# A change to a kernel

A Trainium2 kernel in raw Bass. Each change is traced through the code before it is run; then its result is given, and at the end why.

## The inputs

From the reference program:

~~~python
kernel_name = 'mk_early_fusion_embed_d1_tok_img768_r4_8f1197'
~~~

The reference program's inputs, by name, type and shape:

~~~text
x: float32 [16, 3, 64, 64]
x_txt: int32 [16, 512]
itok_BS_0_15: int32 [16, 512]
itok_BS_0_3: int32 [16, 512]
itok_BS_0_9999: int32 [16, 512]
itok_BS_0_2047: int32 [16, 512]
fside_BS_age_tau: float32 [16, 512]
fside_BS_delays_tau: float32 [16, 512]
L0_tok_W: float32 [192, 768]
L0_tok_b: float32 [192]
L0_txt_word_table: float32 [8000, 192]
L0_txt_modalities_table: float32 [16, 192]
L0_txt_seg_table: float32 [4, 192]
L0_txt_npi_table: float32 [2500, 192]
L0_txt_posi_table: float32 [512, 192]
L0_txt_age_w: float32 [1, 191]
L0_txt_age_b: float32 [191]
L0_txt_age_w0: float32 [1, 1]
L0_txt_age_b0: float32 [1]
L0_txt_delay_w: float32 [1, 191]
L0_txt_delay_b: float32 [191]
L0_txt_delay_w0: float32 [1, 1]
L0_txt_delay_b0: float32 [1]
L0_txt_ln_gamma: float32 [192]
L0_txt_ln_beta: float32 [192]
L0_attn_w_qkv: float32 [576, 192]
L0_attn_w_proj: float32 [192, 192]
L0_attn_b_proj: float32 [192]
L0_ffn_phi: float32 [192, 64, 1]
L0_ffn_scale: float32 [1]
L0_ffn_w1: float32 [64, 192, 768]
L0_ffn_b1: float32 [64, 768]
L0_ffn_w2: float32 [64, 768, 192]
L0_ffn_b2: float32 [64, 192]
~~~

## The kernel

This version passes the check below. Parts that the changes do not touch are left out, as marked.

~~~python
from contextlib import ExitStack
import numpy as np
import concourse.bass as bass
from concourse import mybir
F32 = mybir.dt.float32
I32 = mybir.dt.int32
U32 = mybir.dt.uint32
ALU = mybir.AluOpType
ACT = mybir.ActivationFunctionType
AX = mybir.AxisListType
RMAX = bass.bass_isa.ReduceOp.max
P = 128
B, S, H = 16, 512, 192
NI = 16
N = S + NI
M = 64
PAD = (M - N % M) % M
NP = N + PAD
L = NP // M
NH, D = 12, H // 12
PAIRS = NH // 2
TT = S // P
NT = B * TT
K2 = H // 2
HW = 2 * M
EV = HW + D
ITERS = 6
NE, F = 64, 768
FC = F // P
# ... lines 30 to 34 left out
    ident = np.eye(P, dtype=np.float32)
# ... lines 36 to 50 left out
        self.eng, self.sem, self.base, self.n = eng, sem, 0, 0
# ... lines 52 to 54 left out
    def wait(self, back=0):
        self.eng.wait_ge(self.sem, self.base + (self.n - back))
    def link(self, ins):
        self(ins)
        self.wait()
# ... lines 60 to 62 left out
    def leave(self, turns, what):
        assert self.n == self.per, f"{what}: {self.n} in a turn, {self.per} given"
        self.base, self.n = self.start + self.per * turns, 0
ONE, DMA = 1, 16
def give(eng, ones, transfers, *slots):
    for s in ones + [s for x in slots for s in (*x.full_sem.values(), *x.free_sem.values())]:
        eng.sem_inc(s, ONE)
    for s in transfers:
        eng.sem_inc(s, DMA)
class Slots:
    def __init__(self, sem, name, products):
        self.uses, self.at = {}, {}
# ... lines 75 to 79 left out
    def turn(self, product, i):
        slot, k = self.at[product]
        return i * self.uses[slot] + k
    def claim(self, eng, product, i):
        eng.wait_ge(self.free_sem[self.at[product][0]], ONE + self.turn(product, i))
    def full(self, product):
        return self.full_sem[self.at[product][0]]
    def free(self, product):
        return self.free_sem[self.at[product][0]]
    def wait_full(self, eng, product, i):
        eng.wait_ge(self.full(product), ONE + self.turn(product, i) + 1)
    def wait_free(self, eng, product, i):
        eng.wait_ge(self.free(product), ONE + self.turn(product, i) + 1)
def spread(ap, parts):
    return bass.AP(tensor=ap.tensor, offset=ap.offset, ap=[[0, parts]] + [list(x) for x in ap.ap])
# ... lines 95 to 103 left out
def build(nc, t, probe=None):
    with ExitStack() as ctx:
        def sb(name, shape, dt=F32, where=ctx):
            return where.enter_context(nc.sbuf_tensor(name, shape, dt))
        def sem(name):
            return ctx.enter_context(nc.semaphore(name))
# ... lines 110 to 112 left out
        c.ident = c.const[:, C_ID:C_ID + P]
# ... lines 114 to 116 left out
        c.h_img = sb("h_img", [NI, B, H])
# ... lines 118 to 128 left out
        c.x_dram = nc.dram_tensor("attn2_rows", (B, P, PAIRS, HW), F32, kind="Internal").ap()
        c.pair_dram = nc.dram_tensor("modal_seg_table", (MODAL * SEG, H), F32, kind="Internal").ap()
        with ExitStack() as three:
            c.E = sb("E", [P, B, PAIRS, M], where=three)
            c.rows = sb("rows", [P, B, PAIRS], where=three)
# ... lines 134 to 169 left out
def setup(nc, c, t, sb, sem):
# ... lines 171 to 192 left out
    stats = sb("stats_i", [NI, B, 6])
    mv = sb("mv_i", [NI, B, 2])
    rstd = sb("rstd_i", [NI, B])
    hn_img = sb("hn_img", [NI, B, H])
# ... lines 197 to 200 left out
    ps = c.psum
    with nc.Block() as block:
# ... lines 203 to 320 left out
        def _(v):
# ... lines 322 to 327 left out
            for k in range(6):
                v.wait_ge(pe, 7 + k)
                part, lo = k // 2, 96 * (k % 2)
# ... lines 331 to 337 left out
                for r0, r1, off in runs:
                    src = ps[0:K2, k % 2, 0:H].rearrange("p (e r) -> p e r", e=2)[:, :, r0 - lo:r1 - lo]
                    dst = c.wT[:, :, r0 + off:r1 + off]
                    ins = nc.vector.tensor_copy(dst, src)
# ... lines 342 to 377 left out
            for k in range(2):
                for j in range(2):
                    ch(nc.vector.tensor_tensor(c.phin[:, k, NE * j:NE * j + NE], phi[:, k, :], y[0:K2, :], ALU.mult))
            mark("embed")
            for g in range(4):
                v.wait_ge(pe, 33 + g)
# ... lines 384 to 425 stand in the diff
    q0 = sb("q0", [P, 2, N])
    k1 = sb("k1", [P, NP])
    k2 = sb("k2", [P, NP])
    v = sb("v", [P, TT + 1, H])
# ... lines 430 to 440 stand in the diff
    rstd, rt, ve = sb("rstd", [P, TT]), sb("rt", [P, TT]), sb("ve", [P, TT])
    S = Slots(sem, "lm", LM_PRODUCTS)
    slot = {"A0": 0, "A1": 1, "A2": 2, "A3": 3, "S0": 4, "S1": 6}
    def bank(product):
        return slot[S.at[product][0]]
    cleared = sem("lm_cleared")
# ... lines 447 to 452 stand in the diff
    q_stored = sem("lm_q_stored")
    dve_done, act_done, gp_done = sem("lm_dve"), sem("lm_act"), sem("lm_gp")
    ps = c.psum
    with nc.Block() as block:
        @block.gpsimd
        def _(gp):
            nc.gpsimd.memset(hnT[:], 0.0).then_inc(cleared, 1)
            nc.gpsimd.memset(x2[:], 0.0).then_inc(cleared, 1)
            nc.gpsimd.memset(c.landk[:, :, 0:1, :], 0.0).then_inc(cleared, 1)
            idx_b, spare = sb("idx_b", [P, 4, TT], U32), sb("spare", [P, 1])
            def gathers(b):
                nc.gpsimd.tensor_copy(idx_b[:], c.idx[:, :, bass.ds(b * TT, TT)]).then_inc(gp_done, 1)
                gp.wait_ge(gp_done, b + 1)
# ... lines 466 to 470 left out
                                              ).then_inc(gathered, 16)
            with gp.Fori(0, B) as b:
                gp.wait_ge(emb_in, ONE + b)
                gathers(b)
                gp.wait_ge(gathered, b * (16 * 4 * TT) + 16 * 4 * TT)
# ... lines 476 to 485 stand in the diff
                S.wait_free(sp, "q0a", b)
                sp.dma_start(c.q_dram[b], q0[:]).then_inc(q_stored, 16)
                sp.wait_ge(x2_ready, b + 1)
                sp.dma_start(c.x_dram[b], x2[:]).then_inc(x2_stored, 16)
            with sp.Fori(0, B) as b:
                store(b)
            sp.wait_ge(q_stored, DMA + 16 * B)
            sp.wait_ge(x2_stored, DMA + 16 * B)
        @block.tensor
        def _(te):
            te.wait_ge(cleared, 3)
            def turn(b):
# ... lines 498 to 507 left out
                def rows(product, lo, c0, width):
# ... lines 509 to 512 left out
                    last.then_inc(S.full(product), 1)
# ... lines 514 to 517 left out
                for k, lo in enumerate((0, 128, 192, 320)):
                    for e in range(2):
                        last = nc.tensor.matmul(ps[:, bank("land"), M * k:M * k + M], c.wT[:, e, lo:lo + P], hnl[:, e, :],
                                                start=(e == 0), stop=(e == 1))
                last.then_inc(S.full("land"), 1)
                rows("q1a", 128, 0, HALF)
# ... lines 524 to 535 stand in the diff
                    if k % 2 == 0:
                        S.claim(te, product, b)
                    for e in range(2):
                        last = nc.tensor.matmul(ps[0:rows_n, bank(product), H * (k % 2):H * (k % 2) + H],
                                                hnT[:, e, c0:c0 + rows_n], c.wT[:, e, 448:640],
# ... lines 541 to 546 stand in the diff
                        S.wait_free(te, "k2b", b)
                    if p == 4:
                        S.wait_free(te, "q1b", b)
                    te.wait_ge(exp3, ONE + b * PAIRS + max(p - 1, 0))
                    src = k2 if p < 4 else k1
                    nc.tensor.matmul(ps[:, bank(product), 0:512], ql[:, 2 * p:2 * p + 2, :], src[:, 0:512], start=True, stop=True)
                    nc.tensor.matmul(ps[:, bank(product) + 1, 0:NP - 512], ql[:, 2 * p:2 * p + 2, :], src[:, 512:NP],
                                     start=True, stop=True).then_inc(S.full(product), 1)
                def turn_probs(p):
                    te.wait_ge(exp3, ONE + b * PAIRS + (p + 1))
                    S.claim(te, f"p3T_{p}", b)
# ... lines 558 to 584 stand in the diff
                            j = p % 4
                            last = nc.tensor.matmul(ps[32 * j:32 * j + 32, bank("u"), HW * g:HW * g + HW],
# ... lines 587 to 599 stand in the diff
                nc.tensor.transpose(ps[:, bank("uT"), P:P + M], u[0:M, 1, :], c.ident[0:M, 0:M]).then_inc(S.full("uT"), 1)
            with te.Fori(0, B) as b:
                turn(b)
        @block.scalar
        def _(sc):
# ... lines 605 to 618 stand in the diff
                    S.wait_full(sc, f"hnT{k}", b)
# ... lines 620 to 625 stand in the diff
                S.wait_full(sc, "land", b)
                copy(land[:], ps[:, bank("land"), 0:4 * M].rearrange("p (k m) -> p k m", k=4), 1.0 / L
                     ).then_inc(S.free("land"), 1)
                sc.wait_ge(q_stored, DMA + b * 16)
                for part, half in (("q1a", 0), ("q1b", 1)):
                    S.wait_full(sc, part, b)
                    copy(k1[:, HALF * half:HALF * half + HALF], ps[:, bank(part), 0:HALF]).then_inc(act_done, 1)
                    if half == 0:
                        copy(q0[:, 1, 0:HALF - PAD], ps[:, bank(part), PAD:HALF]).then_inc(S.free(part), 1)
                    else:
                        copy(q0[:, 1, HALF - PAD:N], ps[:, bank(part), 0:HALF]).then_inc(S.free(part), 1)
# ... lines 637 to 665 stand in the diff
            def angles(b):
                for k in range(TT):
                    for j in range(2):
                        ch(nc.vector.scalar_tensor_tensor(turns[:, k, j, :], c.turns_w[:, j, :],
                                                          c.tau[:, j, bass.ds(b * TT + k, 1)], c.turns_b[:, j, :], ALU.mult, ALU.add)) \
                            if (k, j) != (TT - 1, 1) else \
                            nc.vector.scalar_tensor_tensor(turns[:, k, j, :], c.turns_w[:, j, :],
                                                           c.tau[:, j, bass.ds(b * TT + k, 1)], c.turns_b[:, j, :],
                                                           ALU.mult, ALU.add).then_inc(turned, 1)
            def fractions(b):
                ve_.wait_ge(rounded, b + 1)
                ve_.wait_ge(turned, b + 1)
# ... lines 678 to 742 stand in the diff
                ch.link(nc.vector.reciprocal(small[:, 5, :], small[:, 4, :]))
                S.wait_full(ve_, "uT", b)
                uT = ps[:, bank("uT"), 0:H].rearrange("p (k e d) -> p k e d", e=2, d=D)
                at = c.V[:, bass.ds(b, 1), :, :].rearrange("p b k d -> p (b k) d")
# ... lines 747 to 764 stand in the diff
                                      ).then_inc(S.free(f"p3T_{p}"), 1)
# ... lines 766 to 777 stand in the diff
def pseudo_inverse(nc, c, sb, sem):
    peak = sb("peak", [P, 2])
    peak_all = sb("peak_all", [P, 2])
    inv_c = sb("inv_c", [P, 2])
# ... lines 782 to 786 left out
    x2 = sb("x2_in", [P, STREAMS, 3, HW])
# ... lines 788 to 795 left out
    with nc.Block() as block:
        @block.sync
        def _(sp):
            give(sp, [*p1, *r_in, *v_in], [])
            with sp.Fori(0, turns) as i:
                for s in streams:
                    sp.wait_ge(p1[s], ONE + i * PI_V)
                    g = s % 2
                    src = c.x_dram[bass.ds(i * 2 + s // 2, 1), :, 3 * g:3 * g + 3, :].rearrange("b p k m -> (b p) k m")
                    sp.dma_start(x2[:, s], src).then_inc(x2_in, 16)
        @block.gpsimd
        def _(gp):
# ... lines 808 to 814 left out
            with gp.Fori(0, turns) as i:
                ch.enter(i, PI_GP)
                for s in streams:
# ... lines 818 to 820 left out
                    for half in range(2):
                        r0 = M * half
                        src = c.E[r0:r0 + M, bx, 3 * g:3 * g + 3, :].rearrange("p b k m -> p (b k) m")
                        ch.link(nc.gpsimd.tensor_tensor(start[r0:r0 + M, s, :, r0:r0 + M], src,
                                                        inv_c[r0:r0 + M, 1:2].unsqueeze(2).to_broadcast([M, 3, M]), ALU.mult))
                    src = c.V[:, bx, 3 * g:3 * g + 3, :].rearrange("p b k d -> p (b k) d")
                    ch.link(nc.gpsimd.tensor_copy(start[:, s, :, HW:EV], src))
                    for half in range(2):
                        r0 = M * half
                        at = start[r0:r0 + M, s, :, r0:r0 + M]
# ... lines 831 to 834 left out
        def _(te):
            te.wait_ge(cleared, 2)
            def turn(i):
                for k in range(ITERS):
                    for s in streams:
                        if k == 0:
                            te.wait_ge(prep, i * PI_GP + 5 * (s + 1))
                        te.wait_ge(v_in[s], ONE + i * PI_V + k)
                        x = start if k == 0 else ev
                        for p in range(3):
                            last = nc.tensor.matmul(a[s][:, p, :], x[:, s, p, 0:HW], x[:, s, p, :], start=True, stop=True)
                        last.then_inc(p1[s], 1)
                    for s in streams:
                        te.wait_ge(r_in[s], ONE + i * ITERS + (k + 1))
                        lo = 0 if k < ITERS - 1 else HW
                        for p in range(3):
                            last = nc.tensor.matmul(bb[s][:, p, lo:EV], q[:, s, p, 0:HW], r[:, s, p, lo:EV], start=True, stop=True)
                        last.then_inc(p2[s], 1)
                te.wait_ge(x2_in, i * (16 * STREAMS) + 16 * STREAMS)
                for s in streams:
                    te.wait_ge(v_in[s], ONE + i * PI_V + ITERS)
                    for p in range(3):
                        last = nc.tensor.matmul(a[s][:, p, HW:EV], x2[:, s, p, :], ev[:, s, p, HW:EV], start=True, stop=True)
                    last.then_inc(p1[s], 1)
# ... lines 859 to 862 left out
            def turn(i):
                for k in range(ITERS):
                    for s in streams:
                        sc.wait_ge(p1[s], ONE + i * PI_V + (k + 1))
                        nc.scalar.activation(q[:, s], a[s], ACT.Copy).then_inc(q_in[s], 1)
                    if k < ITERS - 1:
                        for s in streams:
                            sc.wait_ge(p2[s], i * ITERS + (k + 1))
                            nc.scalar.activation(ev[:, s, :, 0:HW], bb[s][:, :, 0:HW], ACT.Copy, scale=0.25).then_inc(e_in[s], 1)
# ... lines 872 to 913 left out
TILES = TT + 1
def attention(nc, c, sb, sem):
# ... lines 916 to 925 left out
    stats, mv = sb("stats", [P, TILES, 6]), sb("mv", [P, TILES, 2])
# ... lines 927 to 932 left out
    rt = sb("rt", [P, TILES, 2 * NE])
# ... lines 934 to 939 left out
    F_ = Slots(sem, "at", AT_FRONT)
    R_ = Slots(sem, "at", AT_TAIL)
    banks = {"S0": 0, "I": 0, "S1": 2, "O": 2, "T": 4, "R0": 6, "R1": 7}
    ps = c.psum
# ... lines 944 to 949 left out
    shifted, exp_in = sem("at_shifted"), sem("at_exp_in")
# ... lines 951 to 955 left out
    tiles = [(P, NI + P * k) for k in range(TT)] + [(NI, 0)]
    with nc.Block() as block:
# ... lines 958 to 976 left out
        def _(gp):
# ... lines 978 to 982 left out
            def keys(b):
# ... lines 984 to 987 left out
                gp.wait_ge(kl_in, b + 1)
            def values(b):
                gp.wait_ge(F_.full("outB"), ONE + b)
                for half in range(2):
                    r0 = M * half
                    src = c.V[r0:r0 + M, bass.ds(b, 1), :, :].rearrange("p b k d -> p (b k) d")
                    ins = nc.gpsimd.tensor_copy(zb[r0:r0 + M, :, D * half:D * half + D], src)
                    if half:
                        ins.then_inc(zb_in, 1)
                        gp.wait_ge(zb_in, b + 1)
# ... lines 998 to 1005 stand in the diff
            keys(0)
            values(0)
            keys(1)
            with gp.Fori(0, B - 2) as b:
# ... lines 1010 to 1018 left out
        def _(te):
            te.wait_ge(cleared, 9)
            def scores(k, b):
                c0, n = chunks[k]
                if k == 1:
                    te.wait_ge(F_.free("outB"), ONE + b)
                if k == 0:
                    te.wait_ge(q_in, b * 16 + 16)
                    te.wait_ge(kl_in, b + 1)
                    te.wait_ge(F_.free("out_img"), ONE + b)
                te.wait_ge(shifted, ONE + b * TILES + max(k - 1, 0))
                out = two(f"scores{k}")
                klf = kl[:].rearrange("p h m -> p (h m)")
                nc.tensor.matmul(out[0:n, 0:512], qb[:, 0, c0:c0 + n], klf[:, 0:512], start=True, stop=True)
                nc.tensor.matmul(out[0:n, 512:768], qb[:, 1, c0:c0 + n], klf[:, 512:768], start=True, stop=True
                                 ).then_inc(F_.full(f"scores{k}"), 1)
            def probs(k, b):
                c0, n = chunks[k]
# ... lines 1037 to 1056 left out
            def out_img(b):
                te.wait_ge(shifted, ONE + b * TILES + TILES)
                for p in range(PAIRS):
                    j = p % 4
                    for q in range(2):
                        c0 = 2 * NI * (p // 4) + NI * q
# ... lines 1063 to 1099 left out
                    last = nc.tensor.transpose(one("rt")[:, P * k:P * k + P], rT[:, NI + P * k:NI + P * k + P], c.ident)
# ... lines 1101 to 1155 left out
        def _(sc):
            def copy(dst, src, scale=1.0):
                return nc.scalar.activation(dst, src, ACT.Copy, scale=scale)
# ... lines 1159 to 1206 left out
            def turn(b, front_, tail):
# ... lines 1208 to 1238 left out
            turn(B - 1, False, True)
        @block.vector
        def _(ve):
            ch = Chain(ve, dve_done)
            ve.wait_ge(cleared, 9)
            def front(k, b):
# ... lines 1245 to 1256 stand in the diff
                nc.vector.tensor_tensor(o[0:n, NI:N], two(product)[0:n, 0:S], den[0:n, g, :], ALU.mult).then_inc(F_.free(product), 1)
            def out_img(b):
                F_.wait_full(ve, "out_img", b)
                for g, (o, n) in enumerate(((oA, P), (oB, M))):
                    ch(nc.vector.reciprocal(rden_img[0:n, NI * g:NI * g + NI], two("out_img")[0:n, 2 * NI * g + NI:2 * NI * g + 2 * NI]))
                ch.wait()
                for g, (o, n) in enumerate(((oA, P), (oB, M))):
                    ins = nc.vector.tensor_tensor(o[0:n, 0:NI], two("out_img")[0:n, 2 * NI * g:2 * NI * g + NI],
                                                  rden_img[0:n, NI * g:NI * g + NI], ALU.mult)
                ins.then_inc(F_.free("out_img"), 1)
            def tail0(b):
                R_.wait_full(ve, "proj0", b)
                h = c.h_img[:, bass.ds(b, 1), :].rearrange("p a h -> p (a h)")
                ve.wait_ge(h_in, ONE + b)
                nc.vector.tensor_tensor(hw[0:NI, TT, :], one("proj0")[0:NI, 0:H], h, ALU.add).then_inc(R_.free("proj0"), 1)
                for j in range(2):
                    R_.wait_full(ve, f"proj{1 + j}", b)
                    h = c.h[:, bass.ds(b * TT + 2 * j, 2), :]
# ... lines 1275 to 1282 stand in the diff
                ch.wait()
                nc.vector.tensor_copy(t1[:, 0:1], stats[:, 0, 0:1])
                for k in range(TILES):
                    n = tiles[k][0]
                    ch(nc.vector.bn_aggr(mv[0:n, k, :], stats[0:n, k, :]))
                ch.wait()
            def norms(b):
# ... lines 1290 to 1292 left out
                nc.vector.scalar_tensor_tensor(shift[:], mv[:, :, 0], -1.0, rn[:], ALU.mult, ALU.mult).then_inc(normed, 1)
# ... lines 1294 to 1306 left out
            def tail4(b):
# ... lines 1308 to 1310 left out
                at = c.rsum[:, bass.ds(b, 1), :].rearrange("p b k -> p (b k)")
                ch(nc.vector.reciprocal(at[:, 0:TT], sumC[:, 0:TT]))
                ch(nc.vector.reciprocal(at[0:NI, TT:TILES], sumC[0:NI, TT:TILES]))
            def tail5(b):
# ... lines 1315 to 1317 left out
                src = one("xsT")[0:K2, 0:2 * P].rearrange("p (e n) -> p e n", e=2)[:, :, NE:P]
                nc.vector.tensor_copy(c.xsT[0:K2, :, :, bass.ds(b, 1)].rearrange("p e n b -> p e (n b)"), src).then_inc(R_.free("xsT"), 1)
            def turn(b, front_, tail):
                if front_:
                    front(0, b + 1)
                    front(1, b + 1)
                if tail:
                    tail0(b)
                if front_:
                    front(2, b + 1)
                if tail:
                    statistics(b)
                if front_:
                    front(3, b + 1)
                if tail:
                    norms(b)
                if front_:
                    front(4, b + 1)
                if tail:
                    tail2(b)
                    tail3(b)
                if front_:
                    out(0, b + 1)
                    out_img(b + 1)
                    out(1, b + 1)
                if tail:
                    tail4(b)
                    tail5(b)
# ... lines 1346 to 1351 left out
G = 4
# ... lines 1353 to 1356 left out
    w2 = sb("w2", [P, 2, G, FC, H])
# ... lines 1358 to 1362 left out
    w1_in, w2_in, xg_in, first, gelu, turned, turned_in, second, ys_in, ys_out = ([sem(f"ex_{n}_{u}") for u in range(2)] for n in names)
    ps = c.psum
# ... lines 1365 to 1458 left out
    full, added, stored = sem("co_full"), sem("co_added"), sem("co_stored")
    parts = ((0, 2), (2, 4), (4, 5))
    tiles = [(P, NI + P * k) for k in range(TT)] + [(NI, 0)]
    ps = c.psum
    def bank(u, j):
        return ps[:, 3 * u + j, :]
# ... lines 1465 to 1540 left out
~~~

## The check

Each version is built for the chip and then run in the instruction-level simulator with its race detector on. The run must end, and the outputs must be finite and agree with the reference within bounds. A version can fail by a data race, a semaphore race, a deadlock, NaN or inf, wrong values, a read of memory that it has not written, or a refusal by the build. The simulator fills memory that was never written with NaN and refuses most reads of bytes that still belong to an earlier tile.

## Change 1, to the kernel above

~~~diff
--- before.py
+++ after.py
@@ -384,42 +384,39 @@
                 for j in range(4):
                     ch(nc.vector.tensor_tensor(c.h_img[:, 4 * g + j, :], ps[32 * j:32 * j + NI, g % 2, 0:H], tok_b[:], ALU.add))
             ch.wait()
-            layer_norm(nc, ch, c.h_img, hn_img, stats, mv, rstd, sb("rt_i", [NI, B]), sb("ve_i", [NI, B]), range(B), 1e-5)
+            moments(nc, ch, c.h_img, stats, mv, rstd, sb("rt_i", [NI, B]), sb("ve_i", [NI, B]), B, 1e-5)
+            for k in range(B):
+                ch(nc.vector.tensor_scalar(hn_img[:, k, :], c.h_img[:, k, :], mv[:, k, 0:1], rstd[:, k:k + 1], ALU.subtract, ALU.mult))
             mark("hn_img")
 LOADED = 16 * 27
 SETUP_DVE = dict(qkv=12, proj=14, ids=30, phi_sq=31, pair_rows=34, embed=56, hn_img=132)
-def layer_norm(nc, ch, src, dst, stats, mv, rstd, rt, ve, tiles, eps, ready=None):
-    n = len(tiles)
-    for k in tiles:
+def moments(nc, ch, src, stats, mv, rstd, rt, ve, n, eps):
+    for k in range(n):
         ch(nc.vector.bn_stats(stats[:, k, :], src[:, k, :]))
     ch.wait()
     nc.vector.tensor_copy(rt[:, 0:1], stats[:, 0, 0:1])
-    for k in tiles:
+    for k in range(n):
         ch(nc.vector.bn_aggr(mv[:, k, :], stats[:, k, :]))
     ch.wait()
     ch.link(nc.vector.tensor_scalar(ve[:, 0:n], mv[:, 0:n, 1], eps, None, ALU.add))
     rsqrt(nc, ch, rstd[:, 0:n], rt[:, 0:n], ve[:, 0:n])
-    for k in tiles:
-        ins = nc.vector.tensor_scalar(dst[:, k, :], src[:, k, :], mv[:, k, 0:1], rstd[:, k:k + 1], ALU.subtract, ALU.mult)
-        if ready is None or k != tiles[-1]:
-            ch(ins)
-        else:
-            ins.then_inc(ready, 1)
-    if ready is None:
-        ch.wait()
 HALF = NP // 2
+LM_ATTN2 = {0: "xT0", 1: "xT1", 3: "x0", 5: "x1"}
 LM_PRODUCTS = [("hnT0", "A0"), ("hnT1", "A1"), ("hnT2", "A2"), ("hnT3", "A3"),
                ("k2a", "A0"), ("k2b", "A1"), ("land", "A2"), ("q1a", "A3"), ("q1b", "A0"), ("q0a", "A1"), ("q0b", "A2"),
-               ("sim2", "A3"), ("v01", "A0"), ("v23", "A1"), ("v4", "A2")]
+               ("v01", "A0"), ("v23", "A1"), ("v4", "A2"), ("sim2", "A3")]
 for _p in range(PAIRS):
     LM_PRODUCTS += [(f"sim3_{_p}", f"S{_p % 2}"), (f"p3T_{_p}", "A1" if _p % 2 else "A3"), (f"p3I_{_p}", "A2")]
-LM_PRODUCTS += [("xT0", "A0"), ("xT1", "A1"), ("u", "A2"), ("x0", "A3"), ("x1", "A0"), ("uT", "A1")]
-LM_DVE = 74
+    if _p in LM_ATTN2:
+        LM_PRODUCTS.append((LM_ATTN2[_p], "A0"))
+LM_PRODUCTS += [("u", "A0"), ("uT", "A1")]
+LM_DVE = 70
 def landmarks(nc, c, t, sb, sem):
     got = sb("got", [P, TT, 4, H])
     emb = sb("emb", [P, TT, H])
     turns = sb("turns", [P, TT, 2, H])
     whole = sb("whole", [P, TT, 2, H])
+    hm = sb("hm", [P, TT, H])
     hn = sb("hn", [P, TT, H])
     hnT = sb("hnT", [K2, 2, NP])
     hnl = sb("hnl", [K2, 2, M])
@@ -430,11 +427,11 @@
     land = sb("land", [P, 4, M])
     ql = sb("ql", [P, 12, M])
     w2 = sb("w2", [P, PAIRS, M])
-    e2 = sb("e2", [P, PAIRS, M])
+    e2 = w2
     small = sb("small", [P, 6, PAIRS])
     x2 = sb("x2", [P, PAIRS, HW])
     x2T = sb("x2T", [P, PAIRS, HW])
-    p3 = sb("p3", [P, 2, NP])
+    p3 = sb("p3", [P, 3, NP])
     p3T = sb("p3T", [P, TT + 1, PAIRS, HW])
     u = sb("u", [P, 2, HW])
     stats, mv = sb("stats", [P, TT, 6]), sb("mv", [P, TT, 2])
@@ -447,6 +444,7 @@
     gathered, summed, paired, emb_in = sem("lm_gathered"), sem("lm_summed"), sem("lm_paired"), sem("lm_emb_in")
     turned, rounded, reduced, sined = sem("lm_turned"), sem("lm_rounded"), sem("lm_reduced"), sem("lm_sined")
     hn_ready, img_in, hnT_in = sem("lm_hn_ready"), sem("lm_img_in"), sem("lm_hnT_in")
+    embedded, kept, halfway = sem("lm_embedded"), sem("lm_kept"), sem("lm_halfway")
     hnl_ready, ql_ready = sem("lm_hnl_ready"), sem("lm_ql_ready")
     sub2, exp2, x2_ready, max3, exp3 = sem("lm_sub2"), sem("lm_exp2"), sem("lm_x2_ready"), sem("lm_max3"), sem("lm_exp3")
     x2_stored = sem("lm_x2_stored")
@@ -476,10 +474,15 @@
                 nc.gpsimd.tensor_tensor(got[:, :, 0:2, :], got[:, :, 0:2, :], got[:, :, 2:4, :], ALU.add).then_inc(paired, 1)
                 gp.wait_ge(paired, b + 1)
                 gp.wait_ge(summed, ONE + b)
-                nc.gpsimd.tensor_tensor(emb[:], got[:, :, 0, :], got[:, :, 1, :], ALU.add).then_inc(emb_in, 1)
+                nc.gpsimd.tensor_tensor(emb[:], got[:, :, 0, :], got[:, :, 1, :], ALU.add).then_inc(halfway, 1)
+                gp.wait_ge(sined, b + 1)
+                gp.wait_ge(halfway, 2 * b + 1)
+                nc.gpsimd.tensor_tensor(emb[:], emb[:], whole[:, :, 0, :], ALU.add).then_inc(halfway, 1)
+                gp.wait_ge(halfway, 2 * b + 2)
+                nc.gpsimd.tensor_tensor(emb[:], emb[:], whole[:, :, 1, :], ALU.add).then_inc(emb_in, 1)
         @block.sync
         def _(sp):
-            give(sp, [emb_in, summed, exp3], [q_stored, x2_stored], S)
+            give(sp, [emb_in, summed, exp3, kept], [q_stored, x2_stored], S)
             def store(b):
                 S.wait_free(sp, "q0b", b)
                 S.wait_free(sp, "q1b", b)
@@ -524,12 +527,6 @@
                 rows("q1b", 128, HALF, HALF)
                 rows("q0a", 0, PAD, N // 2)
                 rows("q0b", 0, PAD + N // 2, N // 2)
-                te.wait_ge(ql_ready, b + 1)
-                S.claim(te, "sim2", b)
-                for p in range(PAIRS):
-                    last = nc.tensor.matmul(ps[:, bank("sim2"), M * p:M * p + M], ql[:, 2 * p:2 * p + 2, :],
-                                            land[:, 3 if p < 4 else 1, :], start=True, stop=True)
-                last.then_inc(S.full("sim2"), 1)
                 for k in range(TT + 1):
                     product = ("v01", "v23", "v4")[k // 2]
                     rows_n, c0 = (P, PAD + NI + P * k) if k < TT else (NI, PAD)
@@ -541,6 +538,12 @@
                                                 start=(e == 0), stop=(e == 1))
                     if k % 2 or k == TT:
                         last.then_inc(S.full(product), 1)
+                te.wait_ge(ql_ready, b + 1)
+                S.claim(te, "sim2", b)
+                for p in range(PAIRS):
+                    last = nc.tensor.matmul(ps[:, bank("sim2"), M * p:M * p + M], ql[:, 2 * p:2 * p + 2, :],
+                                            land[:, 3 if p < 4 else 1, :], start=True, stop=True)
+                last.then_inc(S.full("sim2"), 1)
                 def scores(p):
                     product = f"sim3_{p}"
                     if p == 0:
@@ -558,27 +561,37 @@
                     S.claim(te, f"p3I_{p}", b)
                     for k in range(TT):
                         c0 = PAD + NI + P * k
-                        last = nc.tensor.transpose(ps[:, bank(f"p3T_{p}"), HW * k:HW * k + HW], p3[:, p % 2, c0:c0 + P], c.ident)
+                        last = nc.tensor.transpose(ps[:, bank(f"p3T_{p}"), HW * k:HW * k + HW], p3[:, p % 3, c0:c0 + P], c.ident)
                     last.then_inc(S.full(f"p3T_{p}"), 1)
-                    nc.tensor.transpose(ps[0:NI, bank(f"p3I_{p}"), 0:HW], p3[:, p % 2, PAD:PAD + NI], c.ident
+                    nc.tensor.transpose(ps[0:NI, bank(f"p3I_{p}"), 0:HW], p3[:, p % 3, PAD:PAD + NI], c.ident
                                         ).then_inc(S.full(f"p3I_{p}"), 1)
-                scores(0)
-                scores(1)
-                for p in range(PAIRS):
-                    turn_probs(p)
-                    if p + 2 < PAIRS:
-                        scores(p + 2)
-                te.wait_ge(x2_ready, b + 1)
-                for g in range(2):
+                def attn2_turned(g):
+                    te.wait_ge(x2_ready, b + 1)
                     S.claim(te, f"xT{g}", b)
                     for k in range(3):
                         last = nc.tensor.transpose(ps[:, bank(f"xT{g}"), HW * k:HW * k + HW], x2[:, 3 * g + k, :], c.ident)
                     last.then_inc(S.full(f"xT{g}"), 1)
+                def attn2_squared(g):
+                    S.claim(te, f"x{g}", b)
+                    for k in range(3):
+                        last = nc.tensor.matmul(ps[:, bank(f"x{g}"), HW * k:HW * k + HW], x2T[:, 3 * g + k, :],
+                                                x2T[:, 3 * g + k, :], start=True, stop=True)
+                    last.then_inc(S.full(f"x{g}"), 1)
+                scores(0)
+                scores(1)
+                for p in range(PAIRS):
+                    if p + 2 < PAIRS:
+                        scores(p + 2)
+                    turn_probs(p)
+                    if p in LM_ATTN2:
+                        (attn2_turned if p < 2 else attn2_squared)(p // 4 if p > 1 else p)
                 S.claim(te, "u", b)
-                S.wait_free(te, f"p3T_{PAIRS - 1}", b)
-                S.wait_free(te, f"p3I_{PAIRS - 1}", b)
-                S.wait_free(te, f"p3T_{PAIRS - 2}", b)
+                S.wait_free(te, "v4", b)
                 for g in range(2):
+                    S.wait_free(te, f"p3T_{3 + 2 * g}", b)
+                    if g:
+                        S.wait_free(te, "p3T_4", b)
+                    S.wait_free(te, f"p3I_{3 + 2 * g}", b)
                     for k in range(TT + 1):
                         n = P if k < TT else NI
                         for p in range(4 * g, min(4 * g + 4, PAIRS)):
@@ -587,13 +600,6 @@
                                                     v[0:n, k, 32 * p:32 * p + 32], p3T[0:n, k, p, :],
                                                     start=(k == 0), stop=(k == TT))
                 last.then_inc(S.full("u"), 1)
-                for g in range(2):
-                    S.wait_free(te, f"xT{g}", b)
-                    S.claim(te, f"x{g}", b)
-                    for k in range(3):
-                        last = nc.tensor.matmul(ps[:, bank(f"x{g}"), HW * k:HW * k + HW], x2T[:, 3 * g + k, :],
-                                                x2T[:, 3 * g + k, :], start=True, stop=True)
-                    last.then_inc(S.full(f"x{g}"), 1)
                 S.wait_free(te, "u", b)
                 S.claim(te, "uT", b)
                 nc.tensor.transpose(ps[:, bank("uT"), 0:P], u[:, 0, :], c.ident)
@@ -605,14 +611,16 @@
             def copy(dst, src, scale=1.0):
                 return nc.scalar.activation(dst, src, ACT.Copy, scale=scale)
             def rounds(b):
+                sc.wait_ge(emb_in, ONE + b)
                 sc.wait_ge(turned, b + 1)
                 nc.scalar.activation(whole[:], turns[:], ACT.Copy, bias=MAGIC).then_inc(rounded, 1)
             def sines(b):
                 sc.wait_ge(reduced, b + 1)
                 nc.scalar.activation(whole[:], turns[:], ACT.Sin, scale=-TWO_PI).then_inc(sined, 1)
-            def turn(b, with_text):
-                if not isinstance(b, int):
-                    pass
+            def keep(b):
+                sc.wait_ge(embedded, b + 1)
+                copy(c.h[:, bass.ds(b * TT, TT), :], hm[:]).then_inc(kept, 1)
+            def turn(b, following, second, third):
                 sc.wait_ge(S.full("v4"), ONE + b * S.uses["A2"])
                 copy(hnT[:, :, PAD:PAD + NI], c.hnT_img[:, :, bass.ds(b * NI, NI)]).then_inc(img_in, 1)
                 for k in range(TT):
@@ -620,6 +628,8 @@
                     c0 = PAD + NI + P * k
                     copy(hnT[:, :, c0:c0 + P], ps[0:K2, bank(f"hnT{k}"), 0:2 * P].rearrange("p (e n) -> p e n", e=2)
                          ).then_inc(S.free(f"hnT{k}"), 1)
+                if second:
+                    rounds(b + 2)
                 for part, half in (("k2a", 0), ("k2b", 1)):
                     S.wait_full(sc, part, b)
                     copy(k2[:, HALF * half:HALF * half + HALF], ps[:, bank(part), 0:HALF]).then_inc(S.free(part), 1)
@@ -637,29 +647,44 @@
                 for part, half in (("q0a", 0), ("q0b", 1)):
                     S.wait_full(sc, part, b)
                     copy(q0[:, 0, N // 2 * half:N // 2 * half + N // 2], ps[:, bank(part), 0:N // 2]).then_inc(S.free(part), 1)
-                if with_text:
-                    rounds(b + 1)
-                    sines(b + 1)
+                if second:
+                    sines(b + 2)
+                for k, part in enumerate(("v01", "v23", "v4")):
+                    S.wait_full(sc, part, b)
+                    if k < 2:
+                        copy(v[:, 2 * k:2 * k + 2, :], ps[:, bank(part), 0:2 * H].rearrange("p (k h) -> p k h", k=2)).then_inc(S.free(part), 1)
+                    else:
+                        copy(v[0:NI, TT, :], ps[0:NI, bank(part), 0:H]).then_inc(S.free(part), 1)
+                if following:
+                    keep(b + 1)
                 sc.wait_ge(sub2, b + 1)
                 nc.scalar.activation(e2[:], w2[:], ACT.Exp).then_inc(exp2, 1)
-                for p in range(PAIRS):
-                    sc.wait_ge(max3, b * PAIRS + (p + 1))
-                    if p >= 2:
-                        S.wait_full(sc, f"p3I_{p - 2}", b)
-                    src = ps[:, bank(f"sim3_{p}"):bank(f"sim3_{p}") + 2, :].rearrange("p k n -> p (k n)")[:, 0:NP]
-                    nc.scalar.activation(p3[:, p % 2, :], src, ACT.Exp, bias=small[:, 3, p:p + 1],
-                                         accum_out=small[:, 4, p:p + 1]).then_inc(exp3, 1)
-                    S.wait_full(sc, f"p3I_{p}", b)
-                    copy(p3T[0:NI, TT, p, :], ps[0:NI, bank(f"p3I_{p}"), 0:HW]).then_inc(S.free(f"p3I_{p}"), 1)
-                for g in range(2):
-                    S.wait_full(sc, f"xT{g}", b)
-                    copy(x2T[:, 3 * g:3 * g + 3, :], ps[:, bank(f"xT{g}"), 0:3 * HW].rearrange("p (k m) -> p k m", k=3)
-                         ).then_inc(S.free(f"xT{g}"), 1)
+                for p in range(PAIRS + 1):
+                    if p < PAIRS:
+                        sc.wait_ge(max3, b * PAIRS + (p + 1))
+                        if p >= 3:
+                            S.wait_full(sc, f"p3I_{p - 3}", b)
+                        src = ps[:, bank(f"sim3_{p}"):bank(f"sim3_{p}") + 2, :].rearrange("p k n -> p (k n)")[:, 0:NP]
+                        nc.scalar.activation(p3[:, p % 3, :], src, ACT.Exp, bias=small[:, 3, p:p + 1],
+                                             accum_out=small[:, 4, p:p + 1]).then_inc(exp3, 1)
+                    if p:
+                        q = p - 1
+                        S.wait_full(sc, f"p3I_{q}", b)
+                        copy(p3T[0:NI, TT, q, :], ps[0:NI, bank(f"p3I_{q}"), 0:HW]).then_inc(S.free(f"p3I_{q}"), 1)
+                        if q < 2:
+                            S.wait_full(sc, f"xT{q}", b)
+                            copy(x2T[:, 3 * q:3 * q + 3, :], ps[:, bank(f"xT{q}"), 0:3 * HW].rearrange("p (k m) -> p k m", k=3)
+                                 ).then_inc(S.free(f"xT{q}"), 1)
             rounds(0)
             sines(0)
-            with sc.Fori(0, B - 1) as b:
-                turn(b, True)
-            turn(B - 1, False)
+            rounds(1)
+            sines(1)
+            keep(0)
+            with sc.Fori(0, B - 3) as b:
+                turn(b, True, True, True)
+            turn(B - 3, True, True, False)
+            turn(B - 2, True, False, False)
+            turn(B - 1, False, False, False)
         @block.vector
         def _(ve_):
             ch = Chain(ve_, dve_done)
@@ -678,65 +703,68 @@
                 nc.vector.scalar_tensor_tensor(turns[:].rearrange("p a j h -> p (a j h)"), whole[:].rearrange("p a j h -> p (a j h)"),
                                                MAGIC, turns[:].rearrange("p a j h -> p (a j h)"), ALU.subtract, ALU.subtract
                                                ).then_inc(reduced, 1)
+            def embed_moments(b):
+                ve_.wait_ge(emb_in, ONE + b + 1)
+                ch.link(nc.vector.tensor_tensor(emb[:, :, H - 1], emb[:, :, H - 1], c.linear[:, bass.ds(b * TT, TT)], ALU.add))
+                moments(nc, ch, emb, stats, mv, rstd, rt, ve, TT, 1e-12)
             def embed(b):
-                ve_.wait_ge(sined, b + 1)
-                ve_.wait_ge(emb_in, ONE + b + 1)
-                ht = c.h[:, bass.ds(b * TT, TT), :] if not isinstance(b, int) else c.h[:, TT * b:TT * b + TT, :]
-                ch.link(nc.vector.tensor_tensor(hn[:], emb[:], whole[:, :, 0, :], ALU.add))
-                nc.vector.tensor_tensor(hn[:], hn[:], whole[:, :, 1, :], ALU.add).then_inc(summed, 1)
+                ve_.wait_ge(kept, ONE + b)
+                for k in range(TT):
+                    ins = nc.vector.scalar_tensor_tensor(hm[:, k, :], emb[:, k, :], mv[:, k, 0:1], c.gamma, ALU.subtract, ALU.mult)
+                    ch(ins) if k < TT - 1 else ins.then_inc(summed, 1)
                 ve_.wait_ge(summed, ONE + b + 1)
-                ch.link(nc.vector.tensor_tensor(hn[:, :, H - 1], hn[:, :, H - 1], c.linear[:, bass.ds(b * TT, TT)], ALU.add))
-                layer_norm(nc, ch, hn, hn, stats, mv, rstd, rt, ve, range(TT), 1e-12)
-                ch.link(nc.vector.tensor_tensor(hn[:], hn[:], c.gamma[:].unsqueeze(1).to_broadcast([P, TT, H]), ALU.mult))
-                ch.link(nc.vector.tensor_tensor(hn[:], hn[:], c.beta[:].unsqueeze(1).to_broadcast([P, TT, H]), ALU.add))
-                ch(nc.vector.tensor_copy(ht, hn[:]))
-                layer_norm(nc, ch, hn, hn, stats, mv, rstd, rt, ve, range(TT), 1e-5, hn_ready)
-            def turn(b, with_text):
+                for k in range(TT):
+                    ins = nc.vector.scalar_tensor_tensor(hm[:, k, :], hm[:, k, :], rstd[:, k:k + 1], c.beta, ALU.mult, ALU.add)
+                    ch(ins) if k < TT - 1 else ins.then_inc(embedded, 1)
+                ve_.wait_ge(embedded, b + 1)
+            def normalise(b):
+                moments(nc, ch, hm, stats, mv, rstd, rt, ve, TT, 1e-5)
+                for k in range(TT):
+                    ins = nc.vector.tensor_scalar(hn[:, k, :], hm[:, k, :], mv[:, k, 0:1], rstd[:, k:k + 1], ALU.subtract, ALU.mult)
+                    ch(ins) if k < TT - 1 else ins.then_inc(hn_ready, 1)
+            def turn(b, following, second, third):
+                if following:
+                    embed_moments(b + 1)
                 S.wait_free(ve_, "hnT3", b)
                 ve_.wait_ge(img_in, b + 1)
                 nc.vector.tensor_reduce(hnl[:], hnT[:].rearrange("p e (m l) -> p e m l", l=L), AX.X, ALU.add
                                         ).then_inc(hnl_ready, 1)
-                if with_text:
-                    angles(b + 1)
+                if second:
+                    fractions(b + 2)
+                if following:
+                    embed(b + 1)
                 S.wait_free(ve_, "land", b)
                 ch(nc.vector.tensor_tensor(ql[:, 0:8, :], c.mask, land[:, 0:1, :].to_broadcast([P, 8, M]), ALU.mult))
                 nc.vector.tensor_tensor(ql[:, 8:12, :], c.mask[:, 4:8, :], land[:, 2:3, :].to_broadcast([P, 4, M]), ALU.mult
                                         ).then_inc(ql_ready, 1)
                 ch(nc.vector.tensor_copy(c.landk[:, bass.ds(b, 1), :, :].rearrange("p b k m -> p (b k) m"), land[:, 2:4, :]))
-                if with_text:
-                    fractions(b + 1)
+                if following:
+                    normalise(b + 1)
                 S.wait_full(ve_, "sim2", b)
                 sim2 = ps[:, bank("sim2"), 0:PAIRS * M].rearrange("p (k m) -> p k m", m=M)
                 ch.link(nc.vector.tensor_reduce(small[:, 0, :], sim2, AX.X, ALU.max, negate=True))
-                ch(nc.vector.tensor_tensor(w2[:], sim2, small[:, 0, :].unsqueeze(2).to_broadcast([P, PAIRS, M]), ALU.add))
-                ch.wait()
-                ch.link(nc.vector.tensor_copy(small[:, 5, :], small[:, 0, :]))
-                nc.vector.tensor_copy(small[:, 1, :], small[:, 0, :]).then_inc(sub2, 1)
-                nc.vector.tensor_copy(small[:, 2, :], small[:, 0, :]).then_inc(S.free("sim2"), 1)
-                for k, part in enumerate(("v01", "v23", "v4")):
-                    S.wait_full(ve_, part, b)
-                    if k < 2:
-                        nc.vector.tensor_copy(v[:, 2 * k:2 * k + 2, :], ps[:, bank(part), 0:2 * H].rearrange("p (k h) -> p k h", k=2)
-                                              ).then_inc(S.free(part), 1)
-                    else:
-                        nc.vector.tensor_copy(v[0:NI, TT, :], ps[0:NI, bank(part), 0:H]).then_inc(S.free(part), 1)
+                nc.vector.tensor_tensor(w2[:], sim2, small[:, 0, :].unsqueeze(2).to_broadcast([P, PAIRS, M]), ALU.add
+                                        ).then_inc(sub2, 1)
+                ve_.wait_ge(sub2, b + 1)
+                nc.vector.tensor_copy(small[:, 2, 0:1], small[:, 0, 0:1]).then_inc(S.free("sim2"), 1)
                 ve_.wait_ge(exp2, b + 1)
-                ve_.wait_ge(S.free("sim2"), S.turn("sim2", b) + 1)
+                S.wait_free(ve_, "sim2", b)
                 ch.link(nc.vector.tensor_reduce(small[:, 1, :], e2[:], AX.X, ALU.add))
                 ch.link(nc.vector.reciprocal(small[:, 2, :], small[:, 1, :]))
                 ve_.wait_ge(x2_stored, DMA + b * 16)
                 ch(nc.vector.tensor_tensor(x2[0:M, :, 0:M], e2[0:M], small[0:M, 2, :].unsqueeze(2).to_broadcast([M, PAIRS, M]), ALU.mult))
                 nc.vector.tensor_tensor(x2[M:P, :, M:HW], e2[M:P], small[M:P, 2, :].unsqueeze(2).to_broadcast([M, PAIRS, M]), ALU.mult
                                         ).then_inc(x2_ready, 1)
-                ve_.wait_ge(x2_ready, b + 1)
-                ch(nc.vector.tensor_reduce(c.rows[:, bass.ds(b, 1), :].rearrange("p b k -> p (b k)"), x2[:], AX.X, ALU.add))
                 for p in range(PAIRS):
                     S.wait_full(ve_, f"sim3_{p}", b)
                     src = ps[:, bank(f"sim3_{p}"):bank(f"sim3_{p}") + 2, :].rearrange("p k n -> p (k n)")[:, 0:NP]
                     nc.vector.tensor_reduce(small[:, 3, p:p + 1], src, AX.X, ALU.max, negate=True).then_inc(max3, 1)
-                    if p:
-                        probs_out(p - 1, b)
+                    if p >= 2:
+                        probs_out(p - 2, b)
+                squares(0, b)
+                probs_out(PAIRS - 2, b)
                 probs_out(PAIRS - 1, b)
+                squares(1, b)
                 S.wait_full(ve_, "u", b)
                 ch(nc.vector.tensor_copy(u[:, 0, :], ps[:, bank("u"), 0:HW]))
                 nc.vector.tensor_copy(u[0:M, 1, :], ps[0:M, bank("u"), HW:2 * HW]).then_inc(S.free("u"), 1)
@@ -747,18 +775,20 @@
                 ch(nc.vector.tensor_tensor(at[0:M], uT[0:M, :, 0, :], small[0:M, 5, :].unsqueeze(2).to_broadcast([M, PAIRS, D]), ALU.mult))
                 nc.vector.tensor_tensor(at[M:P], uT[M:P, :, 1, :], small[M:P, 5, :].unsqueeze(2).to_broadcast([M, PAIRS, D]),
                                         ALU.mult).then_inc(S.free("uT"), 1)
-                if with_text:
-                    embed(b + 1)
-                for g in range(2):
-                    S.wait_full(ve_, f"x{g}", b)
-                    x = ps[:, bank(f"x{g}"), 0:3 * HW].rearrange("p (k w) -> p k w", w=HW)
-                    for half in range(2):
-                        r0 = M * half
-                        at = c.E[r0:r0 + M, bass.ds(b, 1), 3 * g:3 * g + 3, :].rearrange("p b k w -> p (b k) w")
-                        ins = nc.vector.tensor_copy(at, x[r0:r0 + M, :, r0:r0 + M])
-                        ins.then_inc(S.free(f"x{g}"), 1) if half else ch(ins)
+                ch(nc.vector.tensor_reduce(c.rows[:, bass.ds(b, 1), :].rearrange("p b k -> p (b k)"), x2[:], AX.X, ALU.add))
                 S.wait_free(ve_, "xT1", b)
                 ch(nc.vector.tensor_reduce(c.cols[:, bass.ds(b, 1), :].rearrange("p b k -> p (b k)"), x2T[:], AX.X, ALU.add))
+                if third:
+                    ve_.wait_ge(sined, b + 3)
+                    angles(b + 3)
+            def squares(g, b):
+                S.wait_full(ve_, f"x{g}", b)
+                x = ps[:, bank(f"x{g}"), 0:3 * HW].rearrange("p (k w) -> p k w", w=HW)
+                for half in range(2):
+                    r0 = M * half
+                    at = c.E[r0:r0 + M, bass.ds(b, 1), 3 * g:3 * g + 3, :].rearrange("p b k w -> p (b k) w")
+                    ins = nc.vector.tensor_copy(at, x[r0:r0 + M, :, r0:r0 + M])
+                    ins.then_inc(S.free(f"x{g}"), 1) if half else ch(ins)
             def probs_out(p, b):
                 S.wait_full(ve_, f"p3T_{p}", b)
                 nc.vector.tensor_copy(p3T[:, 0:TT, p, :], ps[:, bank(f"p3T_{p}"), :].rearrange("p (k m) -> p k m", m=HW)
@@ -766,12 +796,20 @@
             ve_.wait_ge(cleared, 3)
             angles(0)
             fractions(0)
+            embed_moments(0)
             embed(0)
-            with ve_.Fori(0, B - 1) as b:
+            angles(1)
+            fractions(1)
+            normalise(0)
+            ve_.wait_ge(sined, 2)
+            angles(2)
+            with ve_.Fori(0, B - 3) as b:
                 ch.enter(b, LM_DVE)
-                turn(b, True)
-                ch.leave(B - 1, "landmarks dve")
-            turn(B - 1, False)
+                turn(b, True, True, True)
+                ch.leave(B - 3, "landmarks dve")
+            turn(B - 3, True, True, False)
+            turn(B - 2, True, False, False)
+            turn(B - 1, False, False, False)
 STREAMS = 4
 PI_GP = 5 * STREAMS
 PI_V = ITERS + 1
@@ -998,8 +1036,8 @@
                     else:
                         ch.link(ins)
             def residual(b):
-                for j in range(3):
-                    R_.wait_free(gp, f"proj{j}", b)
+                R_.wait_free(gp, "proj1", b)
+                R_.wait_free(gp, "proj2", b)
                 ch.link(nc.gpsimd.tensor_copy(c.h[:, bass.ds(b * TT, TT), :], hw[:, 0:TT, :]))
                 nc.gpsimd.tensor_copy(c.h_img[:, bass.ds(b, 1), :], hw[0:NI, TT:TILES, :]).then_inc(h_in, 1)
                 gp.wait_ge(h_in, b + 1)
@@ -1245,12 +1283,12 @@
                 c0, n = chunks[k]
                 F_.wait_full(ve, f"scores{k}", b)
                 src = two(f"scores{k}")[0:n, 0:NH * M].rearrange("p (h m) -> p h m", m=M)
+                ve.wait_ge(shifted, ONE + b * TILES + max(k - 1, 0))
                 ch.link(nc.vector.tensor_reduce(neg[0:n, k % 2, :], src, AX.X, ALU.max, negate=True))
                 if k >= 3:
                     F_.wait_full(ve, f"probs{k - 3}", b)
                 nc.vector.tensor_tensor(e1[0:n, k % 3, :].rearrange("p (h m) -> p h m", m=M), src,
                                         neg[0:n, k % 2, :].unsqueeze(2).to_broadcast([n, NH, M]), ALU.add).then_inc(shifted, 1)
-                ve.wait_ge(shifted, ONE + b * TILES + (k + 1))
             def out(g, b):
                 product, o, n = (("outA", oA, P), ("outB", oB, M))[g]
                 ve.wait_ge(den_in, 2 * b + (g + 1))
@@ -1275,8 +1313,8 @@
                     nc.vector.tensor_tensor(hw[:, 2 * j:2 * j + 2, :], one(f"proj{1 + j}")[:, 0:2 * H].rearrange("p (a h) -> p a h", h=H), h, ALU.add
                                             ).then_inc(R_.free(f"proj{1 + j}"), 1)
             def statistics(b):
-                for j in range(3):
-                    R_.wait_free(ve, f"proj{j}", b)
+                R_.wait_free(ve, "proj1", b)
+                R_.wait_free(ve, "proj2", b)
                 for k in range(TT):
                     ch(nc.vector.bn_stats(stats[:, k, :], hw[:, k, :]))
                 ch(nc.vector.bn_stats(stats[0:NI, TT, :], hw[0:NI, TT, :]))
~~~

### Trace

**1. Hunks.**
- Setup: `layer_norm` becomes `moments` plus a `ch` loop into `hn_img`.
- Products: slot A0 gains xT0, xT1, x0, x1 and u. uT is last on A1, and sim2 moves after v4. `LM_DVE` goes 74 to 70.
- Buffers: `hm` is new, `e2 = w2`, and `p3` has three slots.
- Semaphores: `embedded`, `kept` and `halfway` are new.
- GpSimd: the sum of sines goes into `emb`. `give` adds `kept`.
- Tensor: v comes before sim2, scores run two ahead, attn2 work is interleaved, and the u waits are new.
- Scalar: `rounds` waits `emb_in`, `keep` is new, v copies move here, and p3I copies lag by one.
- Vector: embedding is split into three, angles run three ahead, and `squares` and `rows` move.
- Attention: proj0 waits are dropped, and the `shifted` wait in `front` is moved and weakened.

**2. Chain count.** Let R be the `ch` calls of `rsqrt` (body left out) and Fr those of `fractions`.
- Old turn: embed 30+2R, angles 7, turn body 9+3+2+1, plus Fr. That is 52+2R+Fr = 74, so 2R+Fr = 22.
- New turn: embed_moments 10+R, embed 6, normalise 12+R, angles 7. Body: ql 1, landk 1, negated max 1, sum 1, reciprocal 1, x2 1, squares 2, u 1, reciprocal 1, at 1, rows 1, cols 1, which is 13. The total 48+22 = 70 matches `LM_DVE`.
- Setup still makes B stats, B aggregates, one add and B outputs, so mark 132 holds.
- `ch.leave(B - 3, ...)` matches 13 trips, and turns 13, 14 and 15 follow.

**3. Slot order against issue order.** On A0 the tensor queue writes hnT0, k2a, q1b, v01, xT0 (p=0), xT1 (p=1), x0 (p=3, 3//4=0), x1 (p=5, 5//4=1), u. The list gives the same nine, and each is freed once: Scalar frees the first six, Vector frees x0, x1 and u. A1 has hnT1, k2b, q0a, v23, p3T_1, 3, 5, uT. A2 has hnT2, land, q0b, v4 and six p3I, ten in all. A3 has hnT3, q1a, sim2, p3T_0, 2, 4. Every claim therefore asks for the product just before it, and frees by two engines on one semaphore are serialized by the claims.

**4. Can the interleaved attn2 work deadlock?**
- Tensor: s0 s1 s2 t0 xT0 s3 t1 xT1 s4 t2 s5 t3 x0 t4 t5 x1 u.
- Scalar: e0 e1 c0(+xT0) e2 c1(+xT1) e3 c2 e4 c3 e5 c4 c5.
- Vector: m0 m1 m2 o0 m3 o1 m4 o2 m5 o3 sq0 o4 o5 sq1.
- s2 needs e0; s3 needs e1, which precedes c0. t1 needs p3I_0 freed by c0, which needs only t0. xT1 needs xT0 freed, also c0.
- e2 needs m2, which needs s2. s4 needs e2. t2 needs o0 and c1, and c1 needs t1 and xT1, both earlier on Tensor. s5 needs e3, which needs m3 and c1.
- x0 needs c1; sq0 needs x0. t4 needs o2 and c3; o2 needs t2. t5 needs o3 and c4. x1 needs sq0, and u needs sq1. All arrows point backwards, so no cycle exists.

**5. `p3`, `x2T`, `v`.** e3 writes `p3[:,0]` after p3I_0 is full, which follows the p3T_0 transposes on an in-order matmul queue. In the next turn c5 has already seen p3I_5, so every slot is free. x0 reads `x2T[0:3]`: its claim needs xT1 freed, after the xT0 copy. The next xT0 copy follows a `max3` wait, after Vector's `cols` read. `v` is now written by Scalar. v01 free is covered by claim xT0, v23 by claim p3T_1, and v4 by its own wait. The next overwrite waits for v01 full, issued after u.

**6. Does u's first half read `p3T` too early?** For g=0 the prints wait p3T_3 and p3I_3. p3T_2 was required by `S.claim(te, "p3T_4")` and p3T_1 by the claim of p3T_3. For g=1, p3T_4, p3T_5 and p3I_5 are waited, so all are covered.

**7. `e2 = w2` and `small`.** Vector writes `w2` with `sub2`; Scalar waits `sub2`, rewrites in place, and gives `exp2`. Vector waits `exp2` before reading. The next `w2` write is after Vector's own reads. The copy into `small[:, 2, 0:1]` completes under `S.wait_free(ve_, "sim2", b)` before the reciprocal writes there. `rows` reads `x2` much later; `x2_ready` reached Tensor before xT0, and Vector has since waited on u full.

**8. Sine buffers, first trips.** `rounds(0)` needs emb_in 1, from `give`; GpSimd cannot supply that one, because its increment needs sined 1. `sines(0)` gives sined 1. GpSimd passes halfway 1 and 2 and makes emb_in 2. `rounds(1)` needs emb_in 2, so `whole` is no longer being read. `angles(1)` follows `embed_moments(0)`, which needed emb_in 2, hence sined 1. `angles(2)` waits sined 2. In turn 0, `rounds(2)` needs emb_in 3. GpSimd gets there from summed 2 (`embed(0)`) and sined 2. Turned 3 comes from `angles(2)`.

**9. Middle and last trips.** Turn b needs emb_in b+3, resting on sines(b+1) and embed(b), both earlier turns. `fractions(b+2)` needs rounded b+3, which Scalar gives after the hnT copies, before Vector's `land` wait. `angles(b+3)` waits sined b+3. Turn 12 makes angles 15, turn 13 makes sines 15, turn 14 embeds 15. The flags fit.

**10. `hm`, `emb`, `hn`.** `embed(b)` waits kept 1+b, meaning keep(b-1) finished. The first pass reads `mv`, then summed releases `emb` to GpSimd. The second pass uses `rstd`; no `moments` call lies between `embed_moments(b+1)` and `embed(b+1)`. Algebra: (emb-mean)*gamma, then *rstd+beta, equal to the old result. `normalise(b+1)` writes `hn` after hnT3 of turn b was freed, so the transposes have read it. Earlier chunks of each pass precede the signalled last one on Vector, whose queue the Trainium skill's PSUM page calls strict FIFO.

**11. Operands and space.** `c.gamma` and `c.beta` are passed without `[:]`; their definitions are left out. The former `[:]` indexing with unsqueeze to [P, TT, H] shows shape [P, H]. Whether each is already an access pattern like `c.ident` is not visible. Scalars are [P,1] columns. GpSimd touches only SBUF. Growth: 3072+2304-1536 = 3840 bytes per partition; the total cannot be formed. Three semaphores are added, total also unseen.

**12. Moved v copies.** A bank read by Scalar is rewritten only after its free, and the Vector/Scalar sharing of the sim3 banks is ordered by `max3`. No bank overlap follows.

**13. Attention.** `neg[k % 2]` at k is last read by op k-2. The new wait of 1+5b+(k-1) covers ops 0..k-2. For k=0 and 1, 1+5b covers the previous turn's ops 4 and 3. `e1` is protected by the `probs` waits for k >= 3 and by the `scores` waits for k = 0 to 2, not by the removed one, and no printed Vector line reads `e1`. The dropped proj0 wait covers `hw[0:NI, TT]`, written by Vector before the proj1 and proj2 adds in the same FIFO; both later signals are waited.

**14. Forecast.** No printed line yields a fault. The riskiest new access is `rounds(b+2)` overwriting `whole` while GpSimd sums it, closed by `sc.wait_ge(emb_in, ONE + b)`. Residual doubt lies in the unseen gamma/beta objects and resource totals. The version is expected to pass.

Verdict before the run: it passes the check (chance of passing: 84 in 100).

### Result

The version passed the check.

## Why change 1 passed

A near version deadlocked:

~~~text
DeadlockException: Deadlock detected!
simulate(): machine quiescent with 20 timeline(s) still parked — deadlock:
  Core 0: PE waits for ACT, ACT waits for PE.
  The program has branches, so an instruction said to be still to come may never run.
  Core 0: PE is stuck at I-943 (Matmult, kernel.py:575): lm_A0_free (Sem114) is 7 and must be >= 8. ACT I-1061 (Activation, kernel.py:610) adds 1 on each pass of its loop, and ACT is stuck in that loop at I-1196; 35 more instructions would add to it.
[cut]
~~~

From that version to this one:

~~~diff
--- before.py
+++ after.py
@@ -402,4 +402,5 @@
     rsqrt(nc, ch, rstd[:, 0:n], rt[:, 0:n], ve[:, 0:n])
 HALF = NP // 2
+LM_ATTN2 = {0: "xT0", 1: "xT1", 3: "x0", 5: "x1"}
 LM_PRODUCTS = [("hnT0", "A0"), ("hnT1", "A1"), ("hnT2", "A2"), ("hnT3", "A3"),
                ("k2a", "A0"), ("k2b", "A1"), ("land", "A2"), ("q1a", "A3"), ("q1b", "A0"), ("q0a", "A1"), ("q0b", "A2"),
@@ -407,5 +408,6 @@
 for _p in range(PAIRS):
     LM_PRODUCTS += [(f"sim3_{_p}", f"S{_p % 2}"), (f"p3T_{_p}", "A1" if _p % 2 else "A3"), (f"p3I_{_p}", "A2")]
-    LM_PRODUCTS += [(("xT0", "xT1", "x0", "x1")[_p], "A0")] if _p < 4 else []
+    if _p in LM_ATTN2:
+        LM_PRODUCTS.append((LM_ATTN2[_p], "A0"))
 LM_PRODUCTS += [("u", "A0"), ("uT", "A1")]
 LM_DVE = 70
@@ -582,6 +584,6 @@
                         scores(p + 2)
                     turn_probs(p)
-                    if p < 4:
-                        (attn2_turned, attn2_squared)[p // 2](p % 2)
+                    if p in LM_ATTN2:
+                        (attn2_turned if p < 2 else attn2_squared)(p // 4 if p > 1 else p)
                 S.claim(te, "u", b)
                 S.wait_free(te, "v4", b)
@@ -760,8 +762,8 @@
                     if p >= 2:
                         probs_out(p - 2, b)
+                squares(0, b)
                 probs_out(PAIRS - 2, b)
-                squares(0, b)
+                probs_out(PAIRS - 1, b)
                 squares(1, b)
-                probs_out(PAIRS - 1, b)
                 S.wait_full(ve_, "u", b)
                 ch(nc.vector.tensor_copy(u[:, 0, :], ps[:, bank("u"), 0:HW]))
~~~

The tightest place is the round trip between Tensor and Vector over slot A0. There x1 claims the slot only after x0 is freed, and Vector frees x0 in `squares(0, b)`. In this version Tensor issues t3, x0, t4, t5, x1. Vector runs probs_out 3, then `squares(0, b)`, probs_out 4, probs_out 5, `squares(1, b)`. So x0's free needs only t3 and x0, both ahead of x1, and every arrow points backwards.

The near version issued x0 after t2 and x1 after t3, ahead of t4. Vector put `probs_out(PAIRS - 2, b)`, which is probs_out 4, ahead of `squares(0, b)`. Then x1 waits for squares 0, squares 0 stands behind probs_out 4, that waits for p3T_4, and t4 stands behind x1.

The message fits. On A0, x0 has index 6 and x1 index 7, so x1 must see 8, and 7 means the frees through xT1 have arrived. The missing increment is Vector's, though the message names ACT, which also adds to that semaphore. ACT likely waits for a later turned product. The deciding rule joins `claim`, which is in the code, to in-order queues, which the Trainium skill's PSUM page states. Either reordering alone also removes the cycle by this trace; not run.

On a chip. No chip run of this version is shown, and a pass in the simulator leaves that open.

The trace in hindsight. The forecast was right. Step 4 decided it: it laid out the three queues and placed "sq0 needs x0" ahead of o4, with step 3 giving the A0 order. One clause in step 1 is false: slot A0 does not gain xT0 and x1, which the old list already had on A0; it gains xT1, x0 and u. In step 4, "xT1 needs xT0 freed, also c0" is true but brief: that free comes from the xT0 copy behind c0 and also waits for xT0 itself through `S.wait_full(sc, f"xT{q}", b)`; xT0 is earlier on Tensor, so the conclusion stands. The recounts hold: 52+22 = 74, 48+22 = 70, 3840 bytes. Steps 2 and 11 rested on left-out lines: the body behind R, the gamma and beta objects, and the space and semaphore totals. The pass settles those doubts for this build and simulator.

To carry over. When products sharing one slot are interleaved into a software pipeline, write out each engine's queue and check that the engine freeing product n does not first wait for work queued behind the claim of product n+1.
